# A change to a kernel

A Trainium2 kernel in raw Bass. Each change is traced through the code before it is run; then its result is given, and at the end why.

## The inputs

The reference program's inputs, by name, type and shape:

~~~text
L0_attn_x: float32 [8, 512, 256]
L0_attn_Wq: float32 [256, 256]
L0_attn_Wk: float32 [256, 256]
L0_attn_Wv: float32 [256, 256]
L0_attn_Wb: float32 [256, 4]
L0_attn_conv_q: float32 [256, 1, 4]
L0_attn_conv_k: float32 [256, 1, 4]
L0_attn_conv_v: float32 [256, 1, 4]
L0_attn_g: float32 [64]
L0_attn_Wo: float32 [256, 256]
L0_ffn_centroids: float32 [8, 256]
L0_ffn_ln_g: float32 [8, 256]
L0_ffn_ln_b: float32 [8, 256]
L0_ffn_w1: float32 [8, 256, 1024]
L0_ffn_b1: float32 [8, 1024]
L0_ffn_w2: float32 [8, 1024, 256]
L0_ffn_b2: float32 [8, 256]
~~~

## The kernel

This version passes the check below. Parts that the changes do not touch are left out, as marked.

~~~python
import concourse.bass as bass
from concourse import mybir
from contextlib import ExitStack
P = 128
D = 256
B, L = 8, 512
T = B * L
NT = T // P
TB = L // P
NH, HD = 4, 64
C = 64
NC = L // C
KS = 4
E, F = 8, 1024
FC = F // P
NBLK = NT + E - 1
EPS = 1e-5
LEVELS = [2, 4, 8, 16, 32]
# ... lines 19 to 32 stand in the diff
PRM = {}
_at = 0
for _n, _w in (("taps", 6 * KS), ("ln_g", E * 2), ("ln_b", E * 2), ("b1", E * FC), ("g", 1), ("cw", 2 * (E + NH))):
# ... lines 36 to 38 left out
def block_kernel(nc, x, con, ids, prm, wqkv, wo, w1, w2, b2, out):
# ... lines 40 to 42 left out
    with ctx:
        def sb(name, shape, dt=fp32):
            return ctx.enter_context(nc.sbuf_tensor(name, shape, dt))
        def sem(name):
            return ctx.enter_context(nc.semaphore(name))
# ... lines 48 to 53 left out
        def w1_of(slot, k, h):
            return W[:, bass.ds(slot * WE + (k * F + h * 512), 512)]
        def w2_of(slot, c):
            return W[:, bass.ds(slot * WE + (2 * F + c * D), D)]
        XX = sb("XX", [P, NT, D])
        CO = sb("CO", [P, CON_W])
        PR = sb("PR", [P, PRM_W])
        IDS = sb("IDS", [P, NT + NBLK], i32)
# ... lines 62 to 64 left out
        def con_(name, lo=0, n=None):
            a, w = CON[name]
            return CO[:, a + lo:a + lo + (w if n is None else n)]
        def prm_(name, lo=0, n=None):
# ... lines 69 to 80 stand in the diff
        BETA = sb("BETA", [P, NT, NH])
        SLOT = sb("SLOT", [P, NT], i32)
        EB = sb("EB", [P, 2, NBLK], i32)
        CUMB = sb("CUMB", [P, E], i32)
        IDX = sb("IDX", [P, NBLK], i32)
        XT = sb("XT", [P, 2, L])
        QKV = sb("QKV", [P, 6, L])
        KK = sb("KK", [P, TB, 3 * D])
        KTT = sb("KTT", [P, 4, L])
        RAW = [sb(f"RAW{i}", [P, KS - 1 + L]) for i in range(2)]
        SQ = sb("SQ", [P, 2, L])
        YS = sb("YS", [P, 2, L])
        RK = sb("RK", [P, TB, NH])
        CF = sb("CF", [P, TB, 2, NH])
        LL = sb("LL", [P, 2, L])
# ... lines 96 to 107 left out
        XN = [KKf[:, h * TB * D:(h + 1) * TB * D].rearrange("p (t d) -> p t d", d=D) for h in range(2)]
        XN2 = [KKf[:, 2 * TB * D:3 * TB * D].rearrange("p (t d) -> p t d", d=D),
               KTT[:, 0:2, :].rearrange("p c t -> p (c t)").rearrange("p (t d) -> p t d", d=D)]
        XTA = [KTT[:, 2:4, :], LL[:, :, :]]
        XG = sb("XG", [P, D])
        XGT = sb("XGT", [P, 2, P])
        H = sb("H", [P, 2, 512])
# ... lines 115 to 117 left out
        YT = [H[:, :, :].rearrange("p a b -> p (a b)").rearrange("p (t d) -> p t d", d=D),
# ... lines 119 to 123 left out
        PS = [ctx.enter_context(nc.psum_tensor(f"PS{i}", [P, 512], fp32)) for i in range(8)]
        s_ld_con = sem("ld_con")
        s_ld_x = [sem(f"ld_x{i}") for i in range(B)]
        s_ld_prm = sem("ld_prm")
        s_ld_ids = sem("ld_ids")
        s_x_ready = sem("x_ready")
# ... lines 130 to 132 left out
        s_xn2_ready = sem("xn2_ready")
        s_wait_carrier = sem("wait_carrier")
        s_xn2_stored = [sem(f"xn2_stored{i}") for i in range(2)]
        s_xt_ready = sem("xt_ready")
        s_xt_stored = [sem(f"xt_stored{i}") for i in range(2)]
# ... lines 138 to 146 left out
        s_yt_in = [sem(f"yt_in{i}") for i in range(2)]
        s_summed = sem("summed")
# ... lines 149 to 151 left out
        s_xn_ready = sem("xn_ready")
        s_xx_ready = sem("xx_ready")
        s_slots_ready = sem("slots_ready")
        s_rows_in = sem("rows_in")
# ... lines 156 to 174 stand in the diff
        s_y_ps = sem("y_ps")
        s_ht_dve = sem("ht_dve")
# ... lines 177 to 184 left out
        s_t1_done = sem("t1_done")
# ... lines 186 to 209 left out
        s_ysq_ready = sem("ysq_ready")
        s_qsq_ready = sem("qsq_ready")
# ... lines 212 to 223 stand in the diff
        s_xt_in = sem("xt_in")
        s_ksq_ready = sem("ksq_ready")
# ... lines 226 to 240 left out
            v = XY[:, half, tile * P:(tile + 1) * P].rearrange("p (n c) -> p n c", c=2 * s)
            return v[:, :, half * s:half * s + s]
# ... lines 243 to 253 stand in the diff
            for g in range(B):
                sp.dma_start(XX[:, g * TB:(g + 1) * TB, :],
                             x[g * L:(g + 1) * L, :].rearrange(rows, p=P)).then_inc(s_ld_x[g], 16)
# ... lines 257 to 259 left out
            for g in range(B):
                sp.wait_ge(s_ld_x[g], 16)
                sp.sem_inc(s_x_ready, 1)
            sp.wait_ge(s_ld_ids, 16)
            sp.dma_start(slot_token.rearrange("(p j) a -> p (j a)", p=P), IDS[:, NT:NT + NBLK]
# ... lines 265 to 267 left out
            def store_norms(i, h):
                sp.wait_ge(s_xn2_ready, 2 * i + h + 1)
                sp.sem_inc(s_wait_carrier, 1)
                sp.dma_start(ffn_rows[bass.ds((2 * i + h) * L, L), :].rearrange(rows, p=P),
                             XN2[h]).then_inc(s_xn2_stored[h], 16)
                sp.wait_ge(s_xt_ready, 2 * i + h + 1)
                sp.sem_inc(s_wait_carrier, 1)
                for k in range(2):
                    sp.dma_start(xn_cols[k, :, bass.ds((2 * i + h) * L, L)], XTA[h][:, k, :]
                                 ).then_inc(s_xt_stored[h], 16)
# ... lines 278 to 290 left out
            sp.wait_ge(s_slot_scattered, 16 * NT)
            sp.dma_start(IDX[:, :], slot_token.rearrange("(j p) a -> p (j a)", p=P),
                         allow_slow_non_contiguous=True).then_inc(s_idx_loaded, 16)
            for e in range(RING):
                sp.wait_ge(s_ld_w[e], 32)
                sp.sem_inc(s_w_ready, 1)
            sp.wait_ge(s_eblk_ready, 1)
            for e in range(RING, E):
                done = sp.value_load(CUMB[0:1, e - RING:e - RING + 1], min_val=0, max_val=NBLK)
                sp.wait_ge(s_finished, done + 1)
                sp.sem_inc(s_wait_carrier, 1)
                load_w(e)
                sp.wait_ge(s_ld_w[e], 32)
                sp.sem_inc(s_w_ready, 1)
            sp.wait_ge(s_y_out, 16 * NBLK)
            def fetch(g):
                if g >= 2:
                    sp.wait_ge(s_out_stored[g % 2], 16 * (g // 2))
                sp.dma_start(YT[g % 2], expert_rows[g * L:(g + 1) * L, :].rearrange(rows, p=P)
                             ).then_inc(s_yt_in[g % 2], 16)
            fetch(0)
            fetch(1)
            for g in range(B):
                sp.wait_ge(s_summed, g + 1)
                sp.dma_start(out[g * L:(g + 1) * L, :].rearrange(rows, p=P), YT[g % 2]
                             ).then_inc(s_out_stored[g % 2], 16)
                if g + 2 < B:
                    fetch(g + 2)
            for h in range(2):
                sp.wait_ge(s_out_stored[h], 16 * (B // 2))
        @block.gpsimd
        def _(pool):
# ... lines 323 to 325 left out
            pool.memset(SD[:, :, 0:1], 0.0).then_inc(s_sd_zero, 1)
            pool.memset(XG[:, :], 0.0).then_inc(s_xg_zero, 1)
# ... lines 328 to 333 stand in the diff
                for h in range(2):
                    residual(i, h)
            pool.wait_ge(s_slots_ready, 1)
            pool.wait_ge(s_slot_filled, 16)
            for t in range(NT):
                pool.indirect_dma_start(out=slot_token,
                                        out_offset=bass.IndirectOffsetOnAxis(ap=SLOT[:, t:t + 1], axis=0),
                                        in_=IDS[:, t:t + 1], in_offset=None).then_inc(s_slot_scattered, 16)
            def rows_of(j):
                pool.wait_ge(s_rows_in, 16 * j)
                pool.sem_inc(s_wait_carrier, 1)
                pool.tensor_copy(CUR[0][:, :], IDX[:, bass.ds(j, 1)]).then_inc(s_idx_cur[0], 1)
                pool.wait_ge(s_idx_cur[0], j + 1)
                pool.sem_inc(s_wait_carrier, 1)
                pool.wait_ge(s_xgt_ps, j)
                pool.sem_inc(s_wait_carrier, 1)
# ... lines 350 to 352 left out
            def put(j):
                pool.wait_ge(s_y_out, 16 * j)
                pool.sem_inc(s_wait_carrier, 1)
                pool.tensor_copy(CUR[1][:, :], IDX[:, bass.ds(j, 1)]).then_inc(s_idx_cur[1], 1)
                pool.wait_ge(s_idx_cur[1], j + 1)
                pool.sem_inc(s_wait_carrier, 1)
                pool.wait_ge(s_finished, j + 2)
                pool.sem_inc(s_wait_carrier, 1)
# ... lines 361 to 366 left out
            for h in range(2):
                pool.wait_ge(s_xn2_stored[h], 16 * (B // 2))
# ... lines 369 to 373 left out
            with pool.Fori(2, NBLK - 2) as j:
                rows_of(j + 2)
                put(j - 1)
            for j in range(NBLK - 2, NBLK + 1):
                put(j - 1)
            pool.wait_ge(s_y_out, 16 * NBLK)
        @block.vector
        def _(dve):
            n_chain = [0]
            def chain(ins):
                n_chain[0] += 1
                ins.then_inc(s_route_chain, 1)
# ... lines 386 to 445 stand in the diff
            te = [r.rearrange("p (t e) -> p t e", e=E) for r in RT]
            et = [r.rearrange("p (e t) -> p e t", e=E) for r in RT]
            dve.tensor_reduce(MX[:, :], aff, AX, ALU.max).then_inc(s_route_a, 1)
            dve.wait_ge(s_route_a, 1)
            chain(dve.tensor_tensor(te[0], aff, MX[:, :].unsqueeze(2).to_broadcast([P, NT, E]), ALU.is_ge))
            rank8 = con_("rank8").unsqueeze(1).to_broadcast([P, NT, E])
            chain(dve.tensor_tensor(te[1], te[0], rank8, ALU.mult))
            chain(dve.tensor_reduce(SCR[:, 0, :], te[1], AX, ALU.max))
            dve.tensor_tensor(te[2], rank8, SCR[:, 0, :].unsqueeze(2).to_broadcast([P, NT, E]), ALU.is_equal
                              ).then_inc(s_route_a, 1)
            dve.wait_ge(s_gate_exp, 2)
            chain(dve.tensor_scalar(ALPHA[:, :], ALPHA[:, :], 1.0, None, ALU.add))
            dve.reciprocal(ALPHA[:, :], ALPHA[:, :]).then_inc(s_gates_ready, 1)
            chain(dve.tensor_scalar(BETA[:, :, :], BETA[:, :, :], 1.0, None, ALU.add))
# ... lines 460 to 477 left out
            jb = RB[:, 0:NBLK * E].rearrange("p (j e) -> p j e", e=E)
            eb, e3, e6 = (RB[:, 512 + i * 64:512 + i * 64 + NBLK] for i in range(3))
            dve.tensor_copy(CUMB[:, :], RSM[:, 1, :]).then_inc(s_eblk_ready, 1)
            chain(dve.tensor_tensor(jb, con_("block_ids").rearrange("p (j e) -> p j e", e=E),
                                    RSM[:, 1, :].unsqueeze(1).to_broadcast([P, NBLK, E]), ALU.is_ge))
            chain(dve.tensor_reduce(eb, jb, AX, ALU.add))
            chain(dve.tensor_scalar(eb, eb, float(E - 1), None, ALU.min))
            dve.tensor_copy(EB[:, 0, :], eb).then_inc(s_eblk_ready, 1)
            chain(dve.tensor_scalar(e3, eb, float(RING), float(-RING), ALU.is_ge, ALU.mult))
            chain(dve.tensor_scalar(e6, eb, float(2 * RING), float(-RING), ALU.is_ge, ALU.mult))
            chain(dve.tensor_tensor(e3, e3, e6, ALU.add))
            dve.tensor_tensor(EB[:, 1, :], eb, e3, ALU.add).then_inc(s_eblk_ready, 1)
            dve.wait_ge(s_ld_prm, 16)
            dve.wait_ge(s_ld_wo, 16)
# ... lines 492 to 497 stand in the diff
                e = expert(j)
                dve.wait_ge(s_xgt_ps, j + 1)
                dve.wait_ge(s_h_ps, 2 * j)
                for k in range(2):
                    ins = dve.tensor_scalar(XGT[:, k, :], PS[6][:, k * P:(k + 1) * P],
                                            PR[:, bass.ds(e * 2 + (PRM["ln_g"][0] + k), 1)],
                                            PR[:, bass.ds(e * 2 + (PRM["ln_b"][0] + k), 1)], ALU.mult, ALU.add)
                ins.then_inc(s_xgt_ready, 1)
            def relu(j):
                e = expert(j)
                dve.wait_ge(s_ht_ps, 2 * j + 2)
                dve.wait_ge(s_y_ps, j)
                for c in range(4, FC):
                    ins = dve.tensor_scalar(HT[:, c, :], PS[6][:, (c - 4) * P:(c - 3) * P],
                                            PR[:, bass.ds(e * FC + (PRM["b1"][0] + c), 1)], 0.0, ALU.add, ALU.max)
                ins.then_inc(s_ht_dve, 1)
            def finish(j):
                e = expert(j)
                dve.wait_ge(s_y_ps, j + 1)
                dve.wait_ge(s_y_out, 16 * j)
# ... lines 518 to 531 stand in the diff
                else:
                    dve.wait_ge(s_conv, (6 * f + m) * (KS - 1) + j)
                v = QKV[:, m, :]
                dve.scalar_tensor_tensor(v, RAW[m % 2][:, j:j + L], prm_("taps", m * KS + j, 1), v,
                                         ALU.mult, ALU.add).then_inc(s_conv, 1)
            def back(b, more):
                f = b + 1
                first = isinstance(b, int) and b == 0
# ... lines 540 to 544 left out
                for h in range(2):
                    ins = dve.tensor_tensor(Q8[0][:, h], q8[h], q8[h], ALU.mult)
                ins.then_inc(s_q8_sq, 1)
                dve.wait_ge(s_k_rn, b + 1)
                if first:
                    dve.wait_ge(s_gates_ready, 2)
                beta = BETA[:, bass.ds(b * TB, TB), :]
                dve.tensor_tensor(CF[:, :, 1, :], CF[:, :, 0, :], beta, ALU.mult).then_inc(s_coef, 1)
                part(todo)
                dve.wait_ge(s_coef, b + 1)
                dve.wait_ge(s_wu_done, 4 * b)
                for p in range(2):
                    for t in (2 * p, 2 * p + 1):
                        dve.wait_ge(s_t1_done, 4 * b + t + 1)
                        ps = PS[(1, 3)[t % 2]]
                        kk = KK[:, t, 0:2 * D].rearrange("p (a h d) -> p a h d", a=2, h=NH)
                        for a in range(2):
                            dve.tensor_tensor(kk[:, a], ps[:, 0:D].rearrange("p (h d) -> p h d", h=NH),
                                              CF[:, t, a, :].unsqueeze(2).to_broadcast([P, NH, HD]), ALU.mult)
                        dve.tensor_tensor(KK[:, t, 2 * D:3 * D].rearrange("p (h d) -> p h d", h=NH),
                                          ps[:, D:2 * D].rearrange("p (h d) -> p h d", h=NH),
                                          BETA[:, bass.ds(b * TB + t, 1), :].rearrange("p a h -> p (a h)")
                                          .unsqueeze(2).to_broadcast([P, NH, HD]), ALU.mult
                                          ).then_inc(s_t1_read, 1)
                    for _ in range(4):
                        part(todo)
                dve.wait_ge(s_kwu_ready, 4 * b)
                for u in range(2):
                    dve.wait_ge(s_a_done, 2 * b + u + 1)
                    dve.tensor_tensor(
# ... lines 575 to 577 left out
                        .to_broadcast([P, 2, 2, P]), ALU.mult).then_inc(s_ll_half, 1)
# ... lines 579 to 583 left out
                dve.tensor_tensor(XY[:, :, :].rearrange("p x (t c) -> p x t c", c=P),
                                  LL[:, :, :].rearrange("p x (t c) -> p x t c", c=P),
                                  con_("first_merge").rearrange("p (x c) -> p x c", x=2).unsqueeze(2)
                                  .to_broadcast([P, 2, TB, P]), ALU.mult).then_inc(s_xy_init, 1)
# ... lines 588 to 596 left out
                for l, s in enumerate(LEVELS):
                    dve.wait_ge(s_lv1_done, NL * b + l + 1)
                    dve.tensor_tensor(WV[:, :, :].rearrange("p x (t c) -> p x t c", t=TB),
                                      PS[2][:, :].rearrange("p (x t c) -> p x t c", x=2, t=TB),
                                      con_("merge", l * P, P).rearrange("p (x c) -> p x c", x=2).unsqueeze(2)
                                      .to_broadcast([P, 2, TB, P // 2]), ALU.mult).then_inc(s_lv1_read, 1)
# ... lines 603 to 619 left out
                dve.scalar_tensor_tensor(TT.rearrange("p (t c) -> p t c", c=P),
                                         XY[:, 1, :].rearrange("p (t c) -> p t c", c=P), 3.0,
                                         con_("minus_2i").unsqueeze(1).to_broadcast([P, TB, P]),
                                         ALU.mult, ALU.add).then_inc(s_tt_ready, 1)
                part(todo)
                for t in range(TB):
# ... lines 626 to 639 left out
                    dve.tensor_reduce(KWU[:, :, 2 * t:2 * t + 2], pp.rearrange("p c (n k) -> p c n k", n=2),
                                      AX, ALU.add).then_inc(s_kwu_ready, 1)
# ... lines 642 to 660 left out
                dve.tensor_tensor(Q8[5][:, :, :, :], WU8[:, 0:2], sd8, ALU.mult).then_inc(s_u8_b, 1)
# ... lines 662 to 678 left out
                dve.tensor_tensor(YS[:, :, :], YS[:, :, :], SQ[:, :, :], ALU.add).then_inc(s_ys_ready, 1)
# ... lines 680 to 684 left out
                for h in range(2):
                    dve.wait_ge(s_yn_r, 2 * b + h + 1)
                    dve.tensor_tensor(Y2[:, h, :], Y2[:, h, :], YS[:, h, :], ALU.mult).then_inc(s_o_ready, 1)
                if more:
                    for j in range(KS - 1):
                        tap(f, 5, j)
                part(todo)
                part(todo)
                if first:
                    dve.wait_ge(s_xx_ready, B)
                for u in range(2):
                    dve.wait_ge(s_wo_done, 2 * b + u + 1)
# ... lines 697 to 712 stand in the diff
                    tap(0, m, j)
# ... lines 714 to 716 left out
            with dve.Fori(1, B - 2) as b:
# ... lines 718 to 789 stand in the diff
            act.activation(BETA[:, :, :], AB[:, :, E:E + NH], ACT.Exp, scale=-1.0).then_inc(s_gate_exp, 1)
            def hidden(j, h):
                act.wait_ge(s_h_ps, 2 * j + h + 1)
                if not (isinstance(j, int) and j == 0):
                    act.wait_ge(s_ht_ps, 2 * j + h - 1)
                act.activation(H[:, h, :], PS[4 + h][:, :], ACT.Copy).then_inc(s_h_act, 1)
            def relu(j):
                e = act.value_load(EB[0:1, 0, bass.ds(j, 1)], min_val=0, max_val=E - 1)
                act.wait_ge(s_ht_ps, 2 * j + 1)
                act.wait_ge(s_y_ps, j)
                for c in range(4):
                    ins = act.activation(HT[:, c, :], PS[6][:, c * P:(c + 1) * P], ACT.Relu,
# ... lines 802 to 815 stand in the diff
                    act.dma_start(XT[:, k, :], xn_cols[k, :, bass.ds(f * L, L)]).then_inc(s_xt_in, 16)
            def project(f, m):
                n = 6 * f + m
                act.wait_ge(s_proj_done, n + 1)
                if not (isinstance(f, int) and f == 0 and m < 2):
# ... lines 821 to 827 left out
                act.activation(RAW[m % 2][:, KS - 1:KS - 1 + L], PS[0][:, :], ACT.Copy)
                act.activation(QKV[:, m, :], PS[0][:, :], ACT.Copy, scale=prm_("taps", m * KS + KS - 1, 1)
# ... lines 830 to 840 left out
            def back(b, more):
# ... lines 842 to 850 left out
                act.activation(CF[:, :, 0, :], RK[:, :, :], ACT.Exp, scale=-0.5).then_inc(s_k_rn, 1)
# ... lines 852 to 854 left out
                act.activation(Q8[0][:, :, :, :], PS[3][:, 0:128].rearrange("p (h n c) -> p h n c", h=2, n=NC),
                               ACT.Ln).then_inc(s_q8_ln, 1)
                act.wait_ge(s_q8_ln, b + 1)
                act.activation(Q8[2][:, :, :, :], Q8[0][:, :, :, :], ACT.Exp, scale=-0.5).then_inc(s_q8_r, 1)
                act.activation(Q8[3][:, :, :, :], Q8[0][:, :, :, :], ACT.Exp, scale=0.5).then_inc(s_q8_n, 1)
                act.wait_ge(s_silu_q, b + 1)
                act.activation(SQ[:, :, :], QKV[:, 4:6, :], ACT.Square, scale=EPS ** 0.5).then_inc(s_qsq_ready, 1)
# ... lines 862 to 898 left out
                act.activation(YS[:, :, :], Y2[:, :, :], ACT.Square, scale=HD ** -0.5).then_inc(s_ysq_ready, 1)
# ... lines 900 to 904 left out
                for h in range(2):
                    act.wait_ge(s_yn_done, 2 * b + h + 1)
                    act.activation(YS[:, h, :], PS[2 + h][:, :], ACT.Ln).then_inc(s_yn_ln, 1)
                    act.wait_ge(s_yn_ln, 2 * b + h + 1)
                    act.activation(YS[:, h, :], YS[:, h, :], ACT.Exp, scale=-0.5).then_inc(s_yn_r, 1)
                if more:
                    project(f, 5)
                    if not (isinstance(b, int) and b == B - 2):
# ... lines 913 to 915 left out
                if more:
# ... lines 917 to 924 stand in the diff
            for h in range(2):
                act.wait_ge(s_xt_stored[h], 32 * (B // 2))
# ... lines 927 to 935 left out
            with act.Fori(1, B - 2) as b:
                back(b, True)
            back(B - 2, True)
            back(B - 1, False)
        @block.tensor
# ... lines 941 to 981 stand in the diff
                    pe.wait_ge(s_ht_dve, j - 1)
                for k in range(2):
                    ins = pe.transpose(PS[6][:, k * P:(k + 1) * P], XG[:, k * P:(k + 1) * P], ident)
                ins.then_inc(s_xgt_ps, 1)
            def slot_of(j):
                return pe.value_load(EB[0:1, 1, bass.ds(j, 1)], min_val=0, max_val=RING - 1)
            def up(j, h):
                slot = slot_of(j)
                if h == 0:
                    e = pe.value_load(EB[0:1, 0, bass.ds(j, 1)], min_val=0, max_val=E - 1)
                    pe.wait_ge(s_w_ready, e + 1)
                    pe.wait_ge(s_xgt_ready, j + 1)
                if not (isinstance(j, int) and j == 0):
                    pe.wait_ge(s_h_act, 2 * j + h - 1)
                for k in range(2):
                    ins = pe.matmul(PS[4 + h][:, :], XGT[:, k, :], w1_of(slot, k, h), start=(k == 0), stop=(k == 1))
                ins.then_inc(s_h_ps, 1)
            def turn(j, u):
                pe.wait_ge(s_h_act, 2 * j + u + 1)
                if u == 0:
                    pe.wait_ge(s_xgt_ready, j + 2 if is_block(j + 1) else j + 1)
                else:
                    pe.wait_ge(s_ht_act, j + 1)
                for c in range(4):
                    ins = pe.transpose(PS[6][:, c * P:(c + 1) * P], H[:, u, c * P:(c + 1) * P], ident)
                ins.then_inc(s_ht_ps, 1)
            def down(j, u):
                slot = slot_of(j)
                if u == 0:
                    pe.wait_ge(s_ht_act, j + 1)
                    pe.wait_ge(s_finished, j + 1)
                else:
                    pe.wait_ge(s_ht_dve, j + 1)
                for c in range(4 * u, 4 * u + 4):
                    ins = pe.matmul(PS[7][:, 0:D], HT[:, c, :], w2_of(slot, c), start=(c == 0), stop=(c == FC - 1))
# ... lines 1017 to 1035 stand in the diff
                    if m == 0:
                        pe.wait_ge(s_xt_in, 32 * f + 32)
# ... lines 1038 to 1041 left out
            def back(b, more):
                f = b + 1
                first = isinstance(b, int) and b == 0
# ... lines 1045 to 1054 left out
                pe.wait_ge(s_base_ready, 2 * b)
# ... lines 1056 to 1142 left out
                for h in range(2):
                    pe.matmul(PS[2 + h][:, :], con_("head_ones"), YS[:, h, :], start=True, stop=True
# ... lines 1145 to 1151 left out
                for u in range(2):
# ... lines 1153 to 1155 left out
                                            Y2[:, h, t * P:(t + 1) * P], WOG[:, h, :],
                                            start=(h == 0), stop=(h == 1))
# ... lines 1158 to 1165 stand in the diff
            pe.matmul(PS[7][:, 0:256], ones, RT[2], start=True, stop=True).then_inc(s_counts, 1)
            pe.wait_ge(s_ld_wqkv, 16)
# ... lines 1168 to 1173 left out
            with pe.Fori(1, B - 2) as b:
                back(b, True)
            back(B - 2, True)
            back(B - 1, False)
def constants():
    import numpy as np
    p = np.arange(P)[:, None]
    q = np.arange(P)[None, :]
    same_head = (p // HD == q // HD).astype(np.float32)
    lower = ((p // C == q // C) & (p > q)).astype(np.float32)
    parts = {
        "ident": np.eye(P), "ones": np.ones((P, P)), "head_ones": same_head,
        "head_cols": (p // HD == np.arange(2)[None, :]),
        "neg_strict": np.concatenate([-lower, -lower.T], 1),
        "minus_2i": -2.0 * np.eye(P),
        "tril_rows": np.tile((np.arange(CORR)[None, :] <= np.arange(B)[:, None]).reshape(1, -1), (P, 1)),
        "earlier": (p < q),
        "rank8": np.tile(E - np.arange(E), (P, 1)),
# ... lines 1192 to 1198 stand in the diff
    merge = []
    for s in LEVELS:
        n = np.arange(P // 2)[None, :]
        blk, c = n // s, n % s
        col, tcol = blk * 2 * s + c, blk * 2 * s + s + c
        merge.append((p == col) | ((p // (2 * s) == blk) & (p % (2 * s) >= s)))
        merge.append((p == tcol) | ((p // (2 * s) == blk) & (p % (2 * s) < s)))
    parts["merge"] = np.concatenate(merge, 1)
    out = np.zeros((P, CON_W), np.float32)
    for name, (at, w) in CON.items():
        out[:, at:at + w] = parts[name]
    ids = np.concatenate([P * np.arange(NT)[None, :] + p, np.full((P, NBLK), T)], 1).astype(np.int32)
    return out, ids
def kernel(L0_attn_x, L0_attn_Wq, L0_attn_Wk, L0_attn_Wv, L0_attn_Wb, L0_attn_conv_q, L0_attn_conv_k,
# ... lines 1213 to 1223 left out
    prm = np.concatenate([taps, by_part(L0_ffn_ln_g, 2), by_part(L0_ffn_ln_b, 2), by_part(L0_ffn_b1, FC),
                          np.tile(np.asarray(L0_attn_g), 2).reshape(P, 1),
# ... lines 1226 to 1238 left out
~~~

## The check

Each version is built for the chip and then run in the instruction-level simulator with its race detector on. The run must end, and the outputs must be finite and agree with the reference within bounds. A version can fail by a data race, a semaphore race, a deadlock, NaN or inf, wrong values, a read of memory that it has not written, or a refusal by the build. The simulator fills memory that was never written with NaN and refuses most reads of bytes that still belong to an earlier tile.

## Change 1, to the kernel above

~~~diff
--- before.py
+++ after.py
@@ -19,14 +19,15 @@
 NL = len(LEVELS)
 CORR = B
 RING = 3
-SETS = 7
+SETS = 6
+SLOTS = 33
 CON = {}
 _at = 0
 for _n, _w in (("ident", P), ("ones", P), ("head_ones", P),
                ("head_cols", 2), ("neg_strict", 2 * P), ("first_merge", 2 * P),
                ("merge", NL * P), ("minus_2i", P), ("tril_rows", B * CORR), ("earlier", P),
                ("rank8", E), ("thresholds", E * NT), ("block_ids", NBLK * E), ("not_first", E * NT),
-               ("eps", 1)):
+               ("eps", 1), ("eps_sq", 1)):
     CON[_n] = (_at, _w)
     _at += _w
 CON_W = _at
@@ -69,12 +70,11 @@
             a, w = PRM[name]
             return PR[:, a + lo:a + lo + (w if n is None else n)]
         ident, ones, eps = con_("ident"), con_("ones"), con_("eps")
+        eps_sq = con_("eps_sq")
         CW = prm_("cw").rearrange("p (k n) -> p k n", k=2)
         ST = [sb(f"ST{h}", [P, TB, 6]) for h in range(2)]
         MV = [sb(f"MV{h}", [P, TB, 2]) for h in range(2)]
-        MW = [sb(f"MW{h}", [P, TB, 2]) for h in range(2)]
-        RS = [sb(f"RS{h}", [P, 4, TB]) for h in range(2)]
-        AF = [sb(f"AF{h}", [E + NH, L]) for h in range(2)]
+        RS = sb("RS", [P, 4, NT])
         AB = sb("AB", [P, NT, E + NH])
         MX = sb("MX", [P, NT])
         ALPHA = sb("ALPHA", [P, NT])
@@ -156,19 +156,17 @@
         s_idx_cur = [sem(f"idx_cur{i}") for i in range(2)]
         s_xgt_ps = sem("xgt_ps")
         s_route_chain = sem("route_chain")
-        s_shift1 = sem("shift1")
-        s_stats2 = sem("stats2")
-        s_stats1 = sem("stats1")
-        s_rstd1 = sem("rstd1")
+        s_stats = sem("stats")
+        s_rstd = sem("rstd")
+        s_shift = sem("shift")
         s_xn_t = sem("xn_t")
-        s_rstd2 = sem("rstd2")
-        s_shift2 = sem("shift2")
         s_ab_ready = sem("ab_ready")
         s_route_a = sem("route_a")
         s_gate_exp = sem("gate_exp")
         s_gates_ready = sem("gates_ready")
         s_counts = sem("counts")
         s_wog_ready = sem("wog_ready")
+        s_base_ready = sem("base_ready")
         s_h_ps = sem("h_ps")
         s_xgt_ready = sem("xgt_ready")
         s_ht_ps = sem("ht_ps")
@@ -212,12 +210,8 @@
         s_ys_ready = sem("ys_ready")
         s_yn_r = sem("yn_r")
         s_o_ready = sem("o_ready")
-        s_base_ready = sem("base_ready")
-        s_rstd1_ln = sem("rstd1_ln")
-        s_rstd2_ln = sem("rstd2_ln")
-        s_aff_t = sem("aff_t")
-        s_aff_back = sem("aff_back")
-        s_aff_sb = sem("aff_sb")
+        s_rstd_ln = sem("rstd_ln")
+        s_aff_done = sem("aff_done")
         s_h_act = sem("h_act")
         s_ht_act = sem("ht_act")
         s_proj_done = sem("proj_done")
@@ -243,11 +237,24 @@
         def is_block(j):
             return not isinstance(j, int) or 0 <= j < NBLK
         def parts_of(b):
-            if isinstance(b, int):
-                js = {0: [-1, 0], B - 2: range(1 + SETS * (B - 3), NBLK + 1), B - 1: []}[b]
-            else:
-                js = [(b - 1) * SETS + (1 + r) for r in range(SETS)]
-            return iter([(j, part) for j in js for part in range(6)])
+            js = [SETS * b + (r + 1 - SETS) for r in range(SETS)]
+            if isinstance(b, int) and b == 0:
+                js = [-1, 0]
+            elif isinstance(b, int) and b == B - 1:
+                js = range(1 + SETS * (B - 2), NBLK + 1)
+            todo = [(j, part) for j in js for part in range(6)]
+            places = [[] for _ in range(SLOTS)]
+            for n, p in enumerate(todo):
+                if isinstance(b, int) and b == 0:
+                    places[SLOTS - len(todo) + n].append(p)
+                elif isinstance(b, int) and b == B - 1:
+                    places[n].append(p)
+                else:
+                    places[n * SLOTS // len(todo)].append(p)
+            if isinstance(b, int) and b == B - 1:
+                for g in range(B - 1):
+                    places[SLOTS - B + 1 + g].append((g, 6))
+            return iter(places)
         @block.sync
         def _(sp):
             sp.dma_start(CO[:, :], con).then_inc(s_ld_con, 16)
@@ -328,6 +335,8 @@
             def residual(i, h):
                 pool.wait_ge(s_xn_ready, 2 * i + h + 1)
                 pool.sem_inc(s_wait_carrier, 1)
+                pool.wait_ge(s_xn2_ready, 2 * i + h + 1)
+                pool.sem_inc(s_wait_carrier, 1)
                 v = XX[:, bass.ds((2 * i + h) * TB, TB), :]
                 pool.tensor_tensor(v, v, XN[h], ALU.add).then_inc(s_xx_ready, 1)
             with pool.Fori(0, B // 2) as i:
@@ -386,60 +395,42 @@
                 dve.wait_ge(s_route_chain, n_chain[0])
             def tile_of(g, t):
                 return XX[:, bass.ds(g * TB + t, 1), :].rearrange("p a d -> p (a d)")
-            def statistics(i):
-                for h in range(2):
-                    g = 2 * i + h
-                    dve.wait_ge(s_x_ready, g + 1)
-                    if not isinstance(i, int):
-                        dve.wait_ge(s_shift1, g - 1)
-                        dve.wait_ge(s_stats2, 2 * g - 2)
-                    for t in range(TB):
-                        ins = dve.bn_stats(ST[h][:, t, :], tile_of(g, t))
-                    ins.then_inc(s_stats1, 1)
-                    dve.wait_ge(s_stats1, 2 * g + 1)
-                    dve.sem_inc(s_wait_carrier, 1)
-                    for t in range(TB):
-                        ins = dve.bn_aggr(MV[h][:, t, :], ST[h][:, t, :])
-                    ins.then_inc(s_stats1, 1)
-            def normalise(i):
-                for h in range(2):
-                    g = 2 * i + h
-                    dve.wait_ge(s_rstd1, g + 1)
-                    dve.wait_ge(s_stats1, 2 * g + 2)
-                    dve.scalar_tensor_tensor(RS[h][:, 1, :], MV[h][:, :, 0], -1.0, RS[h][:, 0, :],
-                                             ALU.mult, ALU.mult).then_inc(s_shift1, 1)
-                    dve.wait_ge(s_shift1, g + 1)
-                    if not (isinstance(i, int) and i == 0):
-                        dve.wait_ge(s_xn_t, g - 1)
-                        dve.wait_ge(s_xn2_ready, g - 1)
-                        dve.wait_ge(s_xx_ready, g - 1)
-                    for t in range(TB):
-                        ins = dve.tensor_scalar(XN[h][:, t, :], tile_of(g, t), RS[h][:, 0, t:t + 1],
-                                                RS[h][:, 1, t:t + 1], ALU.mult, ALU.add)
-                    ins.then_inc(s_xn_ready, 1)
-                    dve.wait_ge(s_xn_ready, g + 1)
-                    for t in range(TB):
-                        ins = dve.bn_stats(ST[h][:, t, :], XN[h][:, t, :])
-                    ins.then_inc(s_stats2, 1)
-                    dve.wait_ge(s_stats2, 2 * g + 1)
-                    dve.sem_inc(s_wait_carrier, 1)
-                    for t in range(TB):
-                        ins = dve.bn_aggr(MW[h][:, t, :], ST[h][:, t, :])
-                    ins.then_inc(s_stats2, 1)
-            def second_shift(i):
-                for h in range(2):
-                    g = 2 * i + h
-                    dve.wait_ge(s_rstd2, g + 1)
-                    dve.wait_ge(s_stats2, 2 * g + 2)
-                    dve.scalar_tensor_tensor(RS[h][:, 3, :], MW[h][:, :, 0], -1.0, RS[h][:, 2, :],
-                                             ALU.mult, ALU.mult).then_inc(s_shift2, 1)
-            statistics(0)
-            normalise(0)
+            def statistics(g, h):
+                dve.wait_ge(s_x_ready, g + 1)
+                for t in range(TB):
+                    ins = dve.bn_stats(ST[h][:, t, :], tile_of(g, t))
+                ins.then_inc(s_stats, 1)
+                dve.wait_ge(s_stats, 2 * g + 1)
+                dve.sem_inc(s_wait_carrier, 1)
+                for t in range(TB):
+                    ins = dve.bn_aggr(MV[h][:, t, :], ST[h][:, t, :])
+                ins.then_inc(s_stats, 1)
+            def normalise(i, h):
+                g = 2 * i + h
+                dve.wait_ge(s_rstd, g + 1)
+                dve.wait_ge(s_stats, 2 * g + 2)
+                for n in range(2):
+                    ins = dve.scalar_tensor_tensor(RS[:, 2 + n, bass.ds(g * TB, TB)],
+                                                   MV[h][:, :, 0], -1.0,
+                                                   RS[:, n, bass.ds(g * TB, TB)], ALU.mult, ALU.mult)
+                ins.then_inc(s_shift, 1)
+                dve.wait_ge(s_shift, g + 1)
+                if not (isinstance(i, int) and i == 0):
+                    dve.wait_ge(s_xn_t, g - 1)
+                    dve.wait_ge(s_xx_ready, g - 1)
+                for t in range(TB):
+                    ins = dve.tensor_scalar(XN[h][:, t, :], tile_of(g, t), RS[:, 0, bass.ds(g * TB + t, 1)],
+                                            RS[:, 2, bass.ds(g * TB + t, 1)], ALU.mult, ALU.add)
+                ins.then_inc(s_xn_ready, 1)
+            statistics(0, 0)
+            statistics(1, 1)
+            normalise(0, 0)
             with dve.Fori(1, B // 2) as i:
-                statistics(i)
-                second_shift(i - 1)
-                normalise(i)
-            second_shift(B // 2 - 1)
+                statistics(2 * i, 0)
+                normalise(i - 1, 1)
+                statistics(2 * i + 1, 1)
+                normalise(i, 0)
+            normalise(B // 2 - 1, 1)
             dve.wait_ge(s_ab_ready, B)
             dve.wait_ge(s_ld_con, 16)
             aff = AB[:, :, 0:E]
@@ -492,6 +483,14 @@
             for k in range(2):
                 dve.tensor_scalar(WOG[:, k, :], WOG[:, k, :], prm_("g"), None, ALU.mult).then_inc(s_wog_ready, 1)
             dve.sem_inc(s_finished, 1)
+            def combine(g):
+                dve.wait_ge(s_yt_in[g % 2], 16 * (g // 2) + 16)
+                dve.wait_ge(s_base_ready, 2 * g + 2)
+                for t in range(TB):
+                    n = g * TB + t
+                    ins = dve.scalar_tensor_tensor(YT[g % 2][:, t, :], YT[g % 2][:, t, :], ALPHA[:, n:n + 1],
+                                                   XX[:, n, :], ALU.mult, ALU.add)
+                ins.then_inc(s_summed, 1)
             def expert(j):
                 return dve.value_load(EB[0:1, 0, bass.ds(j, 1)], min_val=0, max_val=E - 1)
             def rows_in(j):
@@ -518,14 +517,15 @@
                 dve.tensor_tensor(YO[:, :], PS[7][:, 0:D], B2[:, bass.ds(e, 1), :].rearrange("p a d -> p (a d)"),
                                   ALU.add).then_inc(s_finished, 1)
             def part(todo):
-                j, n = next(todo, (None, None))
-                if n == 0 and is_block(j + 1):
-                    rows_in(j + 1)
-                elif n == 1 and is_block(j - 1):
-                    finish(j - 1)
-                elif n == 4 and is_block(j):
-                    relu(j)
-                return n is not None
+                for j, n in next(todo):
+                    if n == 0 and is_block(j + 1):
+                        rows_in(j + 1)
+                    elif n == 1 and is_block(j - 1):
+                        finish(j - 1)
+                    elif n == 4 and is_block(j):
+                        relu(j)
+                    elif n == 6:
+                        combine(j)
             def tap(f, m, j):
                 if j == 0:
                     dve.wait_ge(s_proj_read, 6 * f + m + 1)
@@ -697,16 +697,6 @@
                     v = XX[:, bass.ds(b * TB + 2 * u, 2), :]
                     dve.tensor_tensor(v, PS[(1, 3)[u]][:, :].rearrange("p (t d) -> p t d", t=2), v, ALU.add
                                       ).then_inc(s_base_ready, 1)
-                while part(todo):
-                    pass
-            def combine(g):
-                dve.wait_ge(s_yt_in[g % 2], 16 * (g // 2) + 16)
-                dve.wait_ge(s_base_ready, 2 * g + 2)
-                for t in range(TB):
-                    n = g * TB + t
-                    ins = dve.scalar_tensor_tensor(YT[g % 2][:, t, :], YT[g % 2][:, t, :], ALPHA[:, n:n + 1],
-                                                   XX[:, n, :], ALU.mult, ALU.add)
-                ins.then_inc(s_summed, 1)
             dve.wait_ge(s_pads_zeroed, 1)
             for m in range(6):
                 for j in range(KS - 1):
@@ -718,72 +708,64 @@
                 back(b, True)
             back(B - 2, True)
             back(B - 1, False)
-            for g in range(B):
-                combine(g)
+            combine(B - 1)
         @block.scalar
         def _(act):
             log_exp = "natural_log_exp_and_others"
             act.preload_act_table_set(log_exp)
             act.wait_ge(s_ld_con, 16)
-            def rsqrt(out, in_, s_ln, ln_n, s_done):
-                act.activation(out, in_, ACT.Ln, bias=eps).then_inc(s_ln, 1)
-                act.wait_ge(s_ln, ln_n)
-                act.activation(out, out, ACT.Exp, scale=-0.5).then_inc(s_done, 1)
-            def first_rstd(i):
-                for h in range(2):
-                    g = 2 * i + h
-                    act.wait_ge(s_stats1, 2 * g + 2)
-                    if not (isinstance(i, int) and i == 0):
-                        act.wait_ge(s_xn_ready, g - 1)
-                    rsqrt(RS[h][:, 0, :], MV[h][:, :, 1], s_rstd1_ln, g + 1, s_rstd1)
-            def second_rstd(i):
-                for h in range(2):
-                    g = 2 * i + h
-                    act.wait_ge(s_stats2, 2 * g + 2)
-                    rsqrt(RS[h][:, 2, :], MW[h][:, :, 1], s_rstd2_ln, g + 1, s_rstd2)
-            def rest(i):
+            def scales(g, h):
+                act.wait_ge(s_stats, 2 * g + 2)
+                act.sem_inc(s_wait_carrier, 1)
+                var = MV[h][:, :, 1]
+                act.activation(RS[:, 0, bass.ds(g * TB, TB)], var, ACT.Ln, bias=eps)
+                act.activation(RS[:, 1, bass.ds(g * TB, TB)], var, ACT.Ln, scale=1.0 + EPS, bias=eps_sq
+                               ).then_inc(s_rstd_ln, 1)
+                act.wait_ge(s_rstd_ln, g + 1)
+                act.sem_inc(s_wait_carrier, 1)
+                act.activation(RS[:, 0:2, bass.ds(g * TB, TB)], RS[:, 0:2, bass.ds(g * TB, TB)], ACT.Exp,
+                               scale=-0.5).then_inc(s_rstd, 1)
+            def norms(i, h):
                 late = not (isinstance(i, int) and i == 0)
-                for h in range(2):
-                    g = 2 * i + h
-                    act.wait_ge(s_shift2, g + 1)
-                    act.wait_ge(s_rstd2, g + 1)
-                    if late:
-                        act.wait_ge(s_xn2_stored[h], 16 * i)
-                    for t in range(TB):
-                        ins = act.activation(XN2[h][:, t, :], XN[h][:, t, :], ACT.Identity,
-                                             scale=RS[h][:, 2, t:t + 1], bias=RS[h][:, 3, t:t + 1])
-                    ins.then_inc(s_xn2_ready, 1)
-                for h in range(2):
-                    g = 2 * i + h
-                    act.wait_ge(s_xn_t, g + 1)
-                    if late:
-                        act.wait_ge(s_aff_t, g - 1)
-                        act.wait_ge(s_xt_stored[h], 32 * i)
-                    for k in range(2):
-                        ins = act.activation(XTA[h][:, k, :], PS[2 * h + k][:, :], ACT.Copy)
-                    ins.then_inc(s_xt_ready, 1)
-                for h in range(2):
-                    g = 2 * i + h
-                    act.wait_ge(s_aff_t, g + 1)
-                    if late:
-                        act.wait_ge(s_aff_back, g - 1)
-                    act.activation(AF[h][:, :], PS[4 + h][0:E + NH, :], ACT.Copy).then_inc(s_aff_sb, 1)
-                for h in range(2):
-                    g = 2 * i + h
-                    act.wait_ge(s_aff_back, g + 1)
-                    act.activation(AB[:, bass.ds(g * TB, TB), :],
-                                   PS[6 + h][:, 0:TB * (E + NH)].rearrange("p (t n) -> p t n", t=TB), ACT.Copy
-                                   ).then_inc(s_ab_ready, 1)
-            first_rstd(0)
-            second_rstd(0)
-            first_rstd(1)
-            rest(0)
-            second_rstd(1)
-            with act.Fori(2, B // 2) as i:
-                first_rstd(i)
-                rest(i - 1)
-                second_rstd(i)
-            rest(B // 2 - 1)
+                g = 2 * i + h
+                act.wait_ge(s_shift, g + 1)
+                if late:
+                    act.wait_ge(s_xn2_stored[h], 16 * i)
+                act.sem_inc(s_wait_carrier, 1)
+                for t in range(TB):
+                    ins = act.activation(XN2[h][:, t, :], XX[:, bass.ds(g * TB + t, 1), :]
+                                         .rearrange("p a d -> p (a d)"), ACT.Identity,
+                                         scale=RS[:, 1, bass.ds(g * TB + t, 1)],
+                                         bias=RS[:, 3, bass.ds(g * TB + t, 1)])
+                ins.then_inc(s_xn2_ready, 1)
+                act.wait_ge(s_xn_t, g + 1)
+                if late:
+                    act.wait_ge(s_aff_done, g - 1)
+                    act.wait_ge(s_xt_stored[h], 32 * i)
+                for k in range(2):
+                    ins = act.activation(XTA[h][:, k, :], PS[2 * h + k][:, :], ACT.Copy)
+                ins.then_inc(s_xt_ready, 1)
+                if late or h:
+                    affinities(g - 1, 1 - h)
+            def affinities(g, h):
+                act.wait_ge(s_aff_done, g + 1)
+                act.activation(AB[:, bass.ds(g * TB, TB), :],
+                               PS[4 + h][:, 0:TB * (E + NH)].rearrange("p (t n) -> p t n", t=TB), ACT.Copy
+                               ).then_inc(s_ab_ready, 1)
+            scales(0, 0)
+            scales(1, 1)
+            norms(0, 0)
+            scales(2, 0)
+            norms(0, 1)
+            with act.Fori(1, B // 2 - 1) as i:
+                scales(2 * i + 1, 1)
+                norms(i, 0)
+                scales(2 * i + 2, 0)
+                norms(i, 1)
+            scales(B - 1, 1)
+            norms(B // 2 - 1, 0)
+            norms(B // 2 - 1, 1)
+            affinities(B - 1, 1)
             act.wait_ge(s_route_a, 1)
             act.wait_ge(s_ab_ready, B)
             act.activation(ALPHA[:, :], MX[:, :], ACT.Exp, scale=-1.0).then_inc(s_gate_exp, 1)
@@ -802,14 +784,13 @@
                                          bias=PR[:, bass.ds(e * FC + (PRM["b1"][0] + c), 1)])
                 ins.then_inc(s_ht_act, 1)
             def part(todo):
-                j, n = next(todo, (None, None))
-                if n == 2 and is_block(j):
-                    relu(j)
-                elif n == 3 and is_block(j + 1):
-                    hidden(j + 1, 0)
-                elif n == 5 and is_block(j + 1):
-                    hidden(j + 1, 1)
-                return n is not None
+                for j, n in next(todo):
+                    if n == 2 and is_block(j):
+                        relu(j)
+                    elif n == 3 and is_block(j + 1):
+                        hidden(j + 1, 0)
+                    elif n == 5 and is_block(j + 1):
+                        hidden(j + 1, 1)
             def load_xt(f):
                 act.wait_ge(s_proj_done, 6 * f)
                 for k in range(2):
@@ -917,8 +898,6 @@
                     squares_k(f)
                 part(todo)
                 part(todo)
-                while part(todo):
-                    pass
                 if more:
                     silu_q(f)
             act.wait_ge(s_ld_prm, 16)
@@ -941,41 +920,36 @@
         def _(pe):
             pe.wait_ge(s_ld_con, 16)
             pe.wait_ge(s_ld_prm, 16)
-            def norm(i):
-                late = not (isinstance(i, int) and i == 0)
-                for h in range(2):
-                    g = 2 * i + h
-                    pe.wait_ge(s_xn_ready, g + 1)
-                    if late:
-                        pe.wait_ge(s_xt_ready, g - 1)
+            def columns(i, h):
+                g = 2 * i + h
+                pe.wait_ge(s_xn_ready, g + 1)
+                if not (isinstance(i, int) and i == 0):
+                    pe.wait_ge(s_xt_ready, g - 1)
+                for k in range(2):
+                    for t in range(TB):
+                        ins = pe.transpose(PS[2 * h + k][:, t * P:(t + 1) * P],
+                                           XN[h][:, t, k * P:(k + 1) * P], ident)
+                ins.then_inc(s_xn_t, 1)
+            def affinities(i, h):
+                g = 2 * i + h
+                n = E + NH
+                pe.wait_ge(s_xt_ready, g + 1)
+                if not (isinstance(i, int) and i == 0):
+                    pe.wait_ge(s_ab_ready, g - 1)
+                for t in range(TB):
                     for k in range(2):
-                        for t in range(TB):
-                            ins = pe.transpose(PS[2 * h + k][:, t * P:(t + 1) * P],
-                                               XN[h][:, t, k * P:(k + 1) * P], ident)
-                    ins.then_inc(s_xn_t, 1)
-                for h in range(2):
-                    g = 2 * i + h
-                    pe.wait_ge(s_xt_ready, g + 1)
-                    if late:
-                        pe.wait_ge(s_aff_sb, g - 1)
-                    for k in range(2):
-                        ins = pe.matmul(PS[4 + h][0:E + NH, :], CW[:, k, :], XTA[h][:, k, :],
-                                        start=(k == 0), stop=(k == 1))
-                    ins.then_inc(s_aff_t, 1)
-                for h in range(2):
-                    g = 2 * i + h
-                    n = E + NH
-                    pe.wait_ge(s_aff_sb, g + 1)
-                    if late:
-                        pe.wait_ge(s_ab_ready, g - 1)
-                    pe.sem_inc(s_wait_carrier, 1)
-                    for t in range(TB):
-                        ins = pe.transpose(PS[6 + h][:, t * n:(t + 1) * n], AF[h][:, t * P:(t + 1) * P],
-                                           ident[0:n, 0:n])
-                    ins.then_inc(s_aff_back, 1)
-            norm(0)
+                        ins = pe.matmul(PS[4 + h][:, t * n:(t + 1) * n], XTA[h][:, k, t * P:(t + 1) * P],
+                                        CW[:, k, :], start=(k == 0), stop=(k == 1))
+                ins.then_inc(s_aff_done, 1)
+            columns(0, 0)
+            columns(0, 1)
+            affinities(0, 0)
             with pe.Fori(1, B // 2) as i:
-                norm(i)
+                columns(i, 0)
+                affinities(i - 1, 1)
+                columns(i, 1)
+                affinities(i, 0)
+            affinities(B // 2 - 1, 1)
             def rows_t(j):
                 pe.wait_ge(s_rows_in, 16 * j + 16)
                 if not (isinstance(j, int) and j == 0):
@@ -1017,19 +991,18 @@
                 if u:
                     ins.then_inc(s_y_ps, 1)
             def part(todo):
-                j, n = next(todo, (None, None))
-                if n == 0:
-                    if is_block(j + 1):
-                        rows_t(j + 1)
-                    if is_block(j - 1):
-                        down(j - 1, 0)
-                elif n == 1 and is_block(j - 1):
-                    down(j - 1, 1)
-                elif n in (2, 4) and is_block(j):
-                    turn(j, (n - 2) // 2)
-                elif n in (3, 5) and is_block(j + 1):
-                    up(j + 1, (n - 3) // 2)
-                return n is not None
+                for j, n in next(todo):
+                    if n == 0:
+                        if is_block(j + 1):
+                            rows_t(j + 1)
+                        if is_block(j - 1):
+                            down(j - 1, 0)
+                    elif n == 1 and is_block(j - 1):
+                        down(j - 1, 1)
+                    elif n in (2, 4) and is_block(j):
+                        turn(j, (n - 2) // 2)
+                    elif n in (3, 5) and is_block(j + 1):
+                        up(j + 1, (n - 3) // 2)
             def project(f, m, k):
                 if k == 0:
                     pe.wait_ge(s_proj_read, 6 * f + m)
@@ -1158,8 +1131,6 @@
                     ins.then_inc(s_wo_done, 1)
                 part(todo)
                 part(todo)
-                while part(todo):
-                    pass
             pe.wait_ge(s_route_a, 2)
             pe.wait_ge(s_ab_ready, B)
             pe.matmul(PS[6][:, 0:256], con_("earlier"), RT[2], start=True, stop=True)
@@ -1192,7 +1163,7 @@
         "thresholds": np.tile(P * np.arange(NT), (P, E)),
         "block_ids": np.tile(np.repeat(np.arange(NBLK), E), (P, 1)),
         "not_first": np.tile((np.arange(NT) > 0), (P, E)),
-        "eps": np.full((P, 1), EPS),
+        "eps": np.full((P, 1), EPS), "eps_sq": np.full((P, 1), EPS * EPS),
     }
     x1 = np.eye(P) + ((p == q + 1) & (p % 2 == 1))
     parts["first_merge"] = np.concatenate([x1, x1.T], 1)
~~~

### Trace

1. Hunks, in order.
 - Constants: SETS 7 to 6, SLOTS=33, new constant `eps_sq` (one column).
 - RS becomes one [P,4,NT] tile. MW and AF go.
 - Semaphores: s_stats, s_rstd, s_shift, s_rstd_ln, s_aff_done replace the old names; s_base_ready moves.
 - `parts_of` returns an iterator of 33 lists, with `combine` as part 6 in the last `back`.
 - Pool `residual` also waits on s_xn2_ready.
 - DVE: statistics, normalise, combine, part. Combine leaves the tail except for B-1.
 - ACT: scales, norms, affinities, part.
 - PE: columns, affinities (PS4, PS5), part.
 - `while part(todo)` is removed in all three engines.

2. Sizes. NT=32, TB=4, NBLK=39, E+NH=12. RS is 4*32*4=512 B per partition against 2*64 before; MW (64 B) and AF (4096 B) go. Space falls. `parts["eps_sq"]` is [P,1], and CON_W grows with the loop, so `con` and `CO` agree through `CON`.

3. Block coverage. b=0 gives j=-1,0. For b=1..6, js = 6b-5..6b, so b=1 gives 1..6 and b=6 gives 31..36. b=7 gives range(1+36, 40) = 37,38,39. Every j from -1 to 39 appears once. For symbolic b the list is 6*b+(r-5), consistent. b=6 is an int but neither 0 nor 7, so it takes the general list.

4. Places. b=0: 12 parts at 33-12+n = 21..32. b=1..6: 36 parts at n*33//36, from 0 to 35*33//36=32, so some places hold two. b=7: 18 parts at 0..17, then combine g at 33-7+g = 26..32 for g=0..6. If an engine calls `part` more than 33 times, `next(todo)` raises StopIteration; if fewer, parts are lost. Printed DVE calls: one after s_coef, 4 per p (8), one after tt_ready, two near the end; the rest are in omitted lines. The total cannot be formed from the printed lines, nor shown wrong.

5. Is order across engines within parts sound? The list order is unchanged per engine, and each engine runs the same sequence; only its position relative to attention work moves. Could a place on DVE wait for PE work that PE issues only after attention work needing later DVE output? With the same slot index on each engine, the dependencies are part n of one engine on part n-1 or earlier of another. The alignment of slots lies in omitted lines.

6. Combine in b=7. `combine(g)` waits s_yt_in, which follows SP `sp.wait_ge(s_y_out, 16 * NBLK)`. This needs put(38), which needs s_finished >= 40 by `pool.wait_ge(s_finished, j + 2)`. finish(38) is DVE part (39,1), n=12+1=13, before place 26. PE down(38,0/1) are parts (39,0),(39,1) at places 12 and 13. So the wait closes. s_base_ready >= 2g+2 for g<=6: sum 14, reached at the end of back(6). Good. The tail `combine(B-1)` needs 16, after back(7).

7. YT aliases H and one hidden tile. fetch writes H after s_y_out full; H readers (turn) finished by then. Line 119 defines YT[1], left out. The old kernel fetched both tiles under the same wait, while attention of b=7 could still be running; SP code is unchanged, with its fetch tied to s_y_out. But previously the blocks ended in back(6): `range(1+SETS*(B-3), NBLK+1)` = 36..39, so fetch could already start during back(7). So YT[1] was already exposed to that overlap.

8. DVE prologue. statistics(g,h) writes ST[h], MV[h]. In Fori i=1: statistics(2,0) overwrites MV[0] of g=0. Readers: ACT scales(0), and DVE normalise(0,0), which ran `dve.wait_ge(s_rstd, 1)`, so scales(0) is done; the normalise reads ended under `wait_ge(s_shift, 1)`. statistics(3,1) follows normalise(0,1), which waits s_rstd 2 and s_shift 2. Closed. ST[0] rewrite: bn_aggr of g=0 finished by `wait_ge(s_stats, 2)` in normalise. For g=1 the s_stats wait of 3: increments come in DVE order, so the value is exact. In normalise(0,0), s_stats reads 4 possibly and the wait is for 2; fine.

9. RS. ACT writes rows 0,1 for column block g; the increment s_rstd_ln sits only on the second Ln, but ACT completes in order (strict FIFO per the Trainium skill), and the second Ln's increment follows the first Ln. Likewise DVE writes rows 2 and 3 with the increment on the second. RS columns are distinct per g, so no reuse.

10. The Exp over `RS[:, 0:2, bass.ds(...)]` in place is two short rows of four. Numbers: the second norm of XN has variance v/(v+eps), so the double scale is 1/sqrt(v+eps) * 1/sqrt(v/(v+eps)+eps) = 1/sqrt(v+eps*v+eps²). The code's `scale=1+EPS, bias=eps_sq` gives exactly that. The mean term: XN has mean 0; x*r + (-mean*r) matches. XN2 comes from XX.

11. XX hazard. XN2 reads XX, residual writes XX in place. Pool waits s_xn2_ready 2i+h+1, added. DVE statistics and normalise read XX tile g earlier: s_xn_ready covers normalise, and statistics precedes it. Closed.

12. XN[h] reuse: normalise(i,h) waits s_xn_t g-1 and s_xx_ready g-1; for g=2 both are 1. PE columns(0,0) gives 1; pool residual(0,0) gives 1 after XN and xn2 for g=0. ACT no longer reads XN. Closed. XN2[h] reuse is by `s_xn2_stored[h], 16*i`.

13. PSUM. columns(i,h) writes PS[2h..2h+1], waits s_xt_ready g-1. affinities writes PS[4+h], waits s_xt_ready g+1 and s_ab_ready g-1. Each t uses start and stop over disjoint columns of one bank: the second t's start clears bits of the bank, but the first group has closed, so data stays. XTA[h] is overwritten by ACT after s_aff_done g-1; g=2 waits 1. Closed.

14. Order for deadlock. ACT: scales0, scales1, norms(0,0), scales2, norms(0,1)+aff(0), loop i=1: scales3, norms(1,0)+aff(1), scales4, norms(1,1)+aff(2). norms(0,0) needs s_shift 1 and s_xn_t 1. scales2 needs s_stats 6: DVE statistics(2,0) after normalise(0,0). norms(0,1) needs normalise(0,1), which follows. scales3 needs statistics(3,1), next. norms(1,0) needs normalise(1,0), which waits s_xx_ready 1, pool, xn2 1. In norms(1,0), `s_aff_done, g-1`=1: PE affinities(0,0) ran before columns(1,0). aff(1,1) needs s_aff_done 2: PE columns(1,0), affinities(0,1) needs s_xt_ready 2, done. Last: i runs 1..2, scales(7), norms(3,0)+aff(5), norms(3,1)+aff(6), aff(7). s_ab_ready reaches 8. Closed.

15. ACT `norms` with `late or h`: affinities(g-1,1-h); g=1,h=1 gives (0,0). PS index matches PE. The name `affinities` is defined before its first call.

16. SP store_norms(i,h) waits xn2 then xt for each h; ACT issues both in that order, and the stored wait 16*i precedes. Closed.

17. Forecast: the riskiest new access is the combine placed inside back(7), closed by the s_y_out chain of step 6 and s_base_ready 14. The prologue closes on every line followed. The residual doubt is the unseen `part` call count and alignment across engines. A pass is forecast.

Verdict before the run: it passes the check (chance of passing: 66 in 100).

### Result

The version failed with a data race.

~~~text
RaceCondition: Single-core race (core 0)
WRITE(KK) without proper synchronization with prior op READ(KK) which is Pool instruction #19, but this WRITE is only synchronized with Pool instructions through #17.
Prior Instruction I-287 :  PL TensorTensor out=[dt.float32@XX_set:R[Pool_tmp_294][[8192, 128], [1, 1024]]] in=[dt.float32@XX_set:R[Pool_tmp_294][[8192, 128], [1, 1024]], dt.float32@KK_set:[[3072, 128], [1, 1024]]] op=AluOpType.add  update:S[xx_ready]++1
Current Instruction I-981 : DVE TensorTensor wait:S[t1_done]>=1 out=[dt.float32@KK_set:[[3072, 128], [1, 256]]] in=[dt.float32@PS1_set:[[512, 128], [1, 256]], dt.float32@CF_set:[[32, 128], [1, 4], [0, 64]]] op=AluOpType.mult 
~~~

## Trying a fix

The DVE write of `KK[:, 0, 0:D]` in `back(0)`, waiting only `t1_done>=1`, races with a Pool `residual` that reads `KK` from offset 0, which is `XN[0]`. DVE's last prologue wait, in `normalise(3, 1)`, is `s_xx_ready` 6: it covers g=0 to 5, so g=6 is open. The wait for `B` stands behind the KK writes. Formerly part (-1, 0) led the list: Pool's residuals, its `s_xn2_stored` waits, gather 0, PE `rows_t(0)`, DVE `rows_in(0)`. The line `places[SLOTS - len(todo) + n].append(p)` moves that part to place 21, so the chain comes too late. The same chain covered SP's reads of `XN2[0]` in KK and `XN2[1]` in KTT. Direct waits before attention restore the order and keep the new placement; ACT, a likely KTT writer, gets the store wait too.

~~~diff
--- before.py
+++ after.py
@@ -699,4 +699,7 @@
                                       ).then_inc(s_base_ready, 1)
             dve.wait_ge(s_pads_zeroed, 1)
+            dve.wait_ge(s_xx_ready, B)
+            for h in range(2):
+                dve.wait_ge(s_xn2_stored[h], 16 * (B // 2))
             for m in range(6):
                 for j in range(KS - 1):
@@ -904,4 +907,5 @@
             for h in range(2):
                 act.wait_ge(s_xt_stored[h], 32 * (B // 2))
+                act.wait_ge(s_xn2_stored[h], 16 * (B // 2))
             load_xt(0)
             for m in range(6):
~~~

All eight residuals and all four stores of each `XN2` tile precede every attention write on DVE, and ACT has the store order itself. The waits ask for the final totals, 8 and 64, which only prologue work raises, so they add no semaphore race and no cycle. No space changes. The remaining risk is a second ordering that the early parts gave in left-out lines, or the alignment of the 33 places across engines; the run stopped in `back(0)`, before much of that. Chance of passing: 71 in 100.

The patched version passed the check.

The pass bears out that DVE's early wait for `s_xx_ready` closes the reported race; it was not run on a chip. The message names no store, so the DVE waits on `s_xn2_stored` rest on reading the code and were not tested alone. The DVE waits give more order than needed: the first taps, which do not write KK, also wait. ACT's wait rests on a guess at left-out lines and was not tested alone. "Waiting only `t1_done>=1`" is wrong: `s_coef` 1 precedes it. The later `dve.wait_ge(s_xx_ready, B)` is now redundant.

## Why change 1 failed

The rule is the message's: a write must be ordered after every earlier read of its bytes. The passing kernel had the same late wait for B and was protected through the early `rows_in(0)`, whose wait on PE stood behind Pool's residuals. Pool's call for gather 0 is in left-out lines, so its place after the residuals is read from the printed code around it. The Trainium skill's architecture page calls unsynchronised access a real hazard, so a run of the failing version on the chip could give wrong values (not run).

The trace in hindsight. Step 5 went wrong. It saw that for each engine's sequence "only its position relative to attention work moves", and it tested this for deadlock alone. It did not ask which memory ordering the early `rows_in(0)` had supplied. Its claim that a part depends only on "part n-1 or earlier" of another engine is also false: in part 0, DVE's `rows_in(j + 1)` waits for PE's `rows_t(j + 1)`, which is in part 0 too. Step 4 had already found places 21 to 32, so DVE's first block wait was known to come late.

Step 12 closed reuse of `XN[h]` inside the prologue only, and did not reach the next writer of the same bytes in `back(0)`. Its own rule, `s_xx_ready` at g - 1, stops at 6 of 8. Step 16 likewise did not follow the stores of `XN2[0]` to the writes of `KK[:, 2]` and `KK[:, 3]` in `back(0)`, which cover its bytes.

Because steps 5 and 12 stopped short, step 17 ranked the wrong access as riskiest.

To carry over. When a schedule change moves a block of work later, list every wait that block carried and check which memory accesses between its old and new place depended on it, directly or through other engines.
